# A change to a kernel

A Trainium2 kernel in Tile for eight cores. Each change is traced through the code before it is run; then its result is given, and at the end why.

## The inputs

From the reference program:

~~~python
kernel_name = 'mk_flamingo_gated_d1_seqx_r4_51d8a4'
~~~

The reference program's inputs, by name, type and shape, before any split over the cores:

~~~text
x: bfloat16 [16, 256, 256]
ctx_1024: bfloat16 [16, 256, 256]
g_xattn: bfloat16 [1]
g_ffn: bfloat16 [1]
L0_xattn_Wq: bfloat16 [256, 256]
L0_xattn_bq: bfloat16 [256]
L0_xattn_Wk: bfloat16 [256, 256]
L0_xattn_bk: bfloat16 [256]
L0_xattn_Wv: bfloat16 [256, 256]
L0_xattn_bv: bfloat16 [256]
L0_ffn_router_kernel_DE: bfloat16 [256, 8]
L0_ffn_kernel_gating_EDF: bfloat16 [8, 256, 512]
L0_ffn_kernel_up_EDF: bfloat16 [8, 256, 512]
L0_ffn_kernel_down_EFD: bfloat16 [8, 512, 256]
~~~

## The kernel

This version passes the check below.

~~~python
import concourse.bass as bass
import concourse.tile as tile
from concourse import mybir
F32 = mybir.dt.float32
BF16 = mybir.dt.bfloat16
AF = mybir.ActivationFunctionType
OP = mybir.AluOpType
AX = mybir.AxisListType
PSUM = bass.MemoryType.PSUM
P = 128
D = 256
H = 16
HD = 16
E = 8
F = 512
C = 128
EPS = 1e-5
def input_shard_spec():
    ax = ("core_a", "core_b", "hbm")
    return {"x": (ax, None, None), "ctx_1024": (ax, None, None)}
def kernel(tc, ins, outs):
    nc = tc.nc
    x, ctx = ins["x"], ins["ctx_1024"]
    out = outs[0]
    from contextlib import ExitStack
    I32 = mybir.dt.int32
    U32 = mybir.dt.uint32
    F16 = mybir.dt.float16
    ET = mybir.EngineType
    with ExitStack() as st:
        const = st.enter_context(tc.tile_pool(name="const", bufs=1))
        wpool = st.enter_context(tc.tile_pool(name="wpool", bufs=1))
        act = st.enter_context(tc.tile_pool(name="act", bufs=1))
        work = st.enter_context(tc.tile_pool(name="work", bufs=2))
        ps_m = st.enter_context(tc.tile_pool(name="ps_m", bufs=2, space=PSUM))
        ps_x = tc.tile_pool(name="ps_x", bufs=1, space=PSUM)
        ps_xp = ps_x.__enter__()
        def ctile(pool, shape, dt, name):
            return pool.tile(shape, dt, name=name, tag=name)
        def wtile(shape, dt, name, bufs=2):
            return work.tile(shape, dt, name=name, tag=name, bufs=bufs)
        def psum_m(shape, dt):
            return ps_m.tile(shape, dt, name="pm", tag="m")
        xbank = [ps_xp.tile([P, 512], F32, name=f"xb{i}", tag=f"xb{i}") for i in range(6)]
        xt = ctile(act, [P, 2, 2, D], BF16, "xt")
        ct = ctile(act, [P, 2, 2, D], BF16, "ct")
        brow = ctile(const, [1, 2, 2, 4, 32], BF16, "brow")
        bkrow = ctile(const, [1, D], BF16, "bkrow")
        gt = ctile(const, [P, 2], BF16, "gt")
        bvb = ctile(const, [P, D], BF16, "bvb")
        wr = ctile(const, [P, 2, E], BF16, "wr")
        w_in = {n: ctile(wpool, [P, 2, D], BF16, "raw" + n) for n in ("Wk", "Wq", "Wv")}
        wqp = ctile(wpool, [P, 2, 2, 8, 32], BF16, "wqp")
        wkT = ctile(wpool, [P, 2, D], BF16, "wkT")
        wvT = ctile(wpool, [P, 2, D], BF16, "wvT")
        ident = ctile(const, [P, P], BF16, "ident")
        mhalf = ctile(const, [P, 2], F32, "mhalf")
        va = ctile(act, [P, 2, 2, H, HD + 1], BF16, "va")
        tg = ctile(const, [P, 2], F32, "tg")
        dume = ctile(const, [P, 1], F32, "dume")
        warm = ctile(const, [P, 512], BF16, "warm")
        bqk = ctile(const, [P, 6], F32, "bqk")
        cT = ctile(act, [P, 2, 4, P], BF16, "cT")
        xnT = ctile(act, [P, 2, 4, P], BF16, "xnT")
        qT = ctile(act, [P, 2, 4, 2 * P], BF16, "qT")
        kT = ctile(act, [P, 2, 2, 2 * P], BF16, "kT")
        x1 = ctile(act, [P, 2, 2, D], F32, "x1")
        mine = ctile(act, [P, 2, 2, D], BF16, "mine")
        xb = ctile(act, [P, 2, 2, D], F32, "xb")
        tbv = ctile(const, [P, D], F32, "tbv")
        identf = ctile(const, [P, P], F32, "identf")
        onesf = ctile(const, [P, P], F32, "onesf")
        tri = ctile(const, [P, P], BF16, "tri")
        ones = ctile(const, [P, P], BF16, "ones")
        iotac = ctile(const, [P, C, E], BF16, "iotac")
        iota8 = ctile(const, [P, E], F32, "iota8")
        wrc = ctile(const, [P, 2, E], F32, "wrc")
        wrf = ctile(const, [P, 2, E], F32, "wrf")
        V, A, T, G = nc.vector, nc.scalar, nc.tensor, nc.gpsimd
        MS = tc.manual_schedule(engines={ET.PE, ET.Activation, ET.DVE, ET.Pool, ET.SP})
        MS.__enter__()
        def ldw(eng, n):
            eng.dma_start(out=w_in[n][:], in_=ins["L0_xattn_" + n].rearrange("(k p) d -> p k d", p=P))
        def ldx(b):
            nc.sync.dma_start(out=xt[:, b], in_=x[b].rearrange("(p j) d -> p j d", j=2))
        def ldc(b):
            nc.sync.dma_start(out=ct[:, b], in_=ctx[b].rearrange("(p j) d -> p j d", j=2))
        V.memset(warm[:], 1.0)
        V.memset(brow[:], 0.0)
        V.memset(wqp[:], 0.0)
        V.memset(dume[:], 0.0)
        ldx(0)
        ldw(A, "Wk")
        ldc(0)
        ldw(A, "Wq")
        G.memset(ident[:], 0.0)
        G.affine_select(out=ident[:], in_=ident[:], compare_op=OP.not_equal, fill=1.0, base=0,
                        pattern=[[-1, P]], channel_multiplier=1)
        G.memset(mhalf[:], -0.5)
        G.memset(va[:, :, :, :, HD:HD + 1], 1.0)
        G.tensor_copy(out=identf[:], in_=ident[:])
        G.memset(onesf[:], 1.0 / D)
        nc.sync.dma_start(out=bkrow[:], in_=ins["L0_xattn_bk"].rearrange("(o f) -> o f", o=1))
        bqv = ins["L0_xattn_bq"].rearrange("(o a r i) -> o r a i", o=1, r=2, i=HD)
        for par in range(2):
            nc.sync.dma_start(out=brow[:, par].rearrange("o g a i -> o (g a) i")[:, :, HD * par:HD * par + HD],
                              in_=bqv[:, par])
        A.activation(dume[:], dume[:], AF.Exp)
        ldw(nc.sync, "Wv")
        nc.sync.dma_start(out=gt[:, 0:1], in_=ins["g_xattn"][:].partition_broadcast(P))
        ldx(1)
        ldc(1)
        nc.sync.dma_start(out=bvb[:], in_=ins["L0_xattn_bv"][:].partition_broadcast(P))
        nc.sync.dma_start(out=wr[:], in_=ins["L0_ffn_router_kernel_DE"].rearrange("(k p) e -> p k e", p=P))
        nc.sync.dma_start(out=gt[:, 1:2], in_=ins["g_ffn"][:].partition_broadcast(P))
        wg, wu, wd = [], [], []
        for e in range(E):
            g_ = ctile(wpool, [P, 2, F], BF16, f"wg{e}")
            u_ = ctile(wpool, [P, 2, F], BF16, f"wu{e}")
            d_ = ctile(wpool, [P, 4, D], BF16, f"wd{e}")
            nc.sync.dma_start(out=g_[:], in_=ins["L0_ffn_kernel_gating_EDF"][e].rearrange("(k p) f -> p k f", p=P))
            nc.sync.dma_start(out=u_[:], in_=ins["L0_ffn_kernel_up_EDF"][e].rearrange("(k p) f -> p k f", p=P))
            nc.sync.dma_start(out=d_[:], in_=ins["L0_ffn_kernel_down_EFD"][e].rearrange("(k p) d -> p k d", p=P))
            wg.append(g_)
            wu.append(u_)
            wd.append(d_)
        def vcopy(out, in_):
            V.tensor_copy(out=out, in_=in_)
        def acopy(out, in_):
            A.copy(out=out, in_=in_)
        def ln_stats(srcs, tagp):
            n = len(srcs)
            mv = wtile([P, n, 2], F32, "mv" + tagp)
            bs = wtile([P, n, 6], F32, "bs" + tagp)
            for i, s in enumerate(srcs):
                V.bn_stats(out=bs[:, i], in_=s)
            for i, s in enumerate(srcs):
                V.bn_aggr(out=mv[:, i, :], in_=bs[:, i])
            ve = wtile([P, n], F32, "ve" + tagp)
            V.tensor_scalar(out=ve[:], in0=mv[:, :, 1], scalar1=EPS, scalar2=None, op0=OP.add)
            rs = wtile([P, n], F32, "rs" + tagp)
            G.tensor_tensor(out=rs[:], in0=ve[:], in1=mhalf[:, 0:n], op=OP.pow)
            return mv, rs
        def ln_apply(dst, srcs, mv, rs, eng=None):
            for j, s in enumerate(srcs):
                (eng or V).tensor_scalar(out=dst[:, j], in0=s, scalar1=mv[:, j, 0:1], scalar2=rs[:, j:j + 1],
                                op0=OP.subtract, op1=OP.mult)
        def w_transposes(n, dst, ev):
            pt = psum_m([P, 2, D], BF16)
            for dk in range(2):
                for ek in range(2):
                    T.transpose(out=pt[:, dk, ek * P:(ek + 1) * P], in_=w_in[n][:, ek, dk * P:(dk + 1) * P],
                                identity=ident[:])
            if n != "Wq":
                ev(out=dst[:], in_=pt[:])
            else:
                pv = pt[:].rearrange("p k (a r i) -> p k r a i", r=2, i=HD)
                for par in range(2):
                    ev(out=dst[:, :, par, :, HD * par:HD * par + HD], in_=pv[:, :, par])
        def xpose(src, b, dst, ev):
            pt = psum_m([P, 2, 2, P], BF16)
            for j in range(2):
                for dk in range(2):
                    T.transpose(out=pt[:, dk, j], in_=src[:, j, dk * P:(dk + 1) * P], identity=ident[:])
            ev(out=dst[:, :, 2 * b:2 * b + 2], in_=pt[:])
        def wq_of(dk, g):
            return wqp[:, dk, g // 2, 4 * (g % 2):4 * (g % 2) + 4].rearrange("p a i -> p (a i)")
        def wk_of(dk, g):
            return wkT[:, dk, g * P:(g + 1) * P]
        def proj(b, dst, w_of, src, bcol, alloc, g0, ng, engs):
            pp = alloc([P, ng, 2 * P], F32)
            for gg in range(ng):
                for dk in range(2):
                    T.matmul(pp[:, gg], lhsT=w_of(dk, g0 + gg), rhs=src[:, dk, 2 * b:2 * b + 2].rearrange("p j t -> p (j t)"),
                             start=(dk == 0), stop=(dk == 1))
            for gg in range(ng):
                g = g0 + gg
                bias = bqk[:, bcol + g:bcol + g + 1]
                if engs[gg] == "v":
                    V.tensor_scalar(out=dst[:, b, g], in0=pp[:, gg], scalar1=bias, scalar2=None, op0=OP.add)
                else:
                    A.activation(dst[:, b, g], pp[:, gg], AF.Identity, bias=bias)
        def vproj(b):
            pv = psum_m([P, 2, D], F32)
            for j in range(2):
                for dk in range(2):
                    T.matmul(pv[:, j], lhsT=cT[:, dk, 2 * b + j], rhs=wvT[:, dk], start=(dk == 0), stop=(dk == 1))
            V.tensor_scalar(out=va[:, b, :, :, 0:HD], in0=pv[:].rearrange("p j (h i) -> p j h i", h=H),
                            scalar1=tg[:, 0:1], scalar2=None, op0=OP.mult)
        for i in range(5):
            T.matmul(xbank[4][:], lhsT=warm[:, 0:P], rhs=warm[:], start=True, stop=True)
        def xtile(i, bf):
            t = xbank[i]
            return lambda shape, dt: t[:].rearrange("p (g t) -> p g t", g=2)[:, 0:shape[1]]
        mv0, rs0 = ln_stats([xt[:, 0, j] for j in range(2)], "1")
        w_transposes("Wk", wkT, vcopy)
        xpose(ct[:, 0], 0, cT, acopy)
        w_transposes("Wq", wqp, acopy)
        pb = psum_m([P, 6, 2], BF16)
        for g in range(4):
            T.transpose(out=pb[:, g, 0:1], in_=brow[:, g // 2, g % 2].rearrange("o a i -> o (a i)"), identity=ident[0:1, 0:1])
        for g in range(2):
            T.transpose(out=pb[:, 4 + g, 0:1], in_=bkrow[:, g * P:(g + 1) * P], identity=ident[0:1, 0:1])
        xn0 = wtile([P, 2, D], BF16, "xn")
        ln_apply(xn0, [xt[:, 0, j] for j in range(2)], mv0, rs0)
        vcopy(out=bqk[:], in_=pb[:, :, 0])
        proj(0, kT, wk_of, cT, 4, xtile(2, 0), 0, 2, "aa")
        xpose(xn0, 0, xnT, vcopy)
        w_transposes("Wv", wvT, acopy)
        proj(0, qT, wq_of, xnT, 0, xtile(0, 0), 0, 1, "a")
        proj(0, qT, wq_of, xnT, 0, xtile(1, 0), 2, 1, "v")
        proj(0, qT, wq_of, xnT, 0, psum_m, 1, 1, "v")
        proj(0, qT, wq_of, xnT, 0, psum_m, 3, 1, "v")
        A.activation(tg[:, 0:1], gt[:, 0:1], AF.Tanh)
        ps_x.__exit__(None, None, None)
        ps_o = st.enter_context(tc.tile_pool(name="ps_o", bufs=1, space=PSUM, reuse_waits="tile"))
        ps_s = tc.tile_pool(name="ps_s", bufs=2, space=PSUM, reuse_waits="tile")
        ps_sp = ps_s.__enter__()
        def psum_s(shape, dt=F32):
            return ps_sp.tile(shape, dt, name="sc", tag="sc")
        def psum_o(shape=(P, 2, 512)):
            return ps_o.tile(list(shape), F32, name="po", tag="po")
        mv1 = {"s": ln_stats([xt[:, 1, j] for j in range(2)], "1")}
        G.memset(tri[:], 1.0)
        G.affine_select(out=tri[:], in_=tri[:], compare_op=OP.is_gt, fill=0.0, base=0,
                        pattern=[[1, P]], channel_multiplier=-1)
        G.affine_select(out=tri[:], in_=tri[:], compare_op=OP.not_equal, fill=512.0, base=0,
                        pattern=[[-1, P]], channel_multiplier=1)
        G.memset(ones[:], 1.0)
        G.iota(iotac[:], pattern=[[1, C], [0, E]], base=0, channel_multiplier=0, allow_small_or_imprecise_dtypes=True)
        G.iota(iota8[:], pattern=[[1, E]], base=0, channel_multiplier=0, allow_small_or_imprecise_dtypes=True)
        po = {}
        def scores(b, hp):
            G_, t = divmod(hp, 4)
            par, a2 = divmod(t, 2)
            sc = psum_s([P, 2, 2, 2 * P])
            for kt in range(2):
                for i in range(2):
                    r = 32 * (2 * a2 + i)
                    T.matmul(sc[:, i, kt], lhsT=kT[r:r + 32, b, G_, kt * P:(kt + 1) * P],
                             rhs=qT[r:r + 32, b, 2 * par + G_, :], start=True, stop=True)
            pr = wtile([P, 2, 2, 2 * P], BF16, "pr", 6)
            A.activation(pr[:], sc[:], AF.Exp, scale=0.25)
            return pr
        def av(b, hp, pr):
            if hp == 0:
                po[b] = psum_o()
            pov = po[b][:, :, 0:H * (HD + 1)].rearrange("p j (h i) -> p j h i", h=H)
            G_, t = divmod(hp, 4)
            par, a2 = divmod(t, 2)
            for i in range(2):
                h = 8 * G_ + 2 * (2 * a2 + i) + par
                for j in range(2):
                    for kt in range(2):
                        T.matmul(pov[:, j, h], lhsT=pr[:, i, kt, j * P:(j + 1) * P], rhs=va[:, b, kt, h],
                                 start=(kt == 0), stop=(kt == 1))
        def attn_out(b):
            pov = po[b][:, :, 0:H * (HD + 1)].rearrange("p j (h i) -> p j h i", h=H)
            rl = wtile([P, 2, H], F32, "rl")
            V.reciprocal(out=rl[:], in_=pov[:, :, :, HD])
            at = wtile([P, 2, H, HD], F32, "at")
            V.tensor_tensor(out=at[:], in0=pov[:, :, :, 0:HD],
                            in1=rl[:].unsqueeze(3).to_broadcast([P, 2, H, HD]), op=OP.mult)
            V.tensor_tensor(out=x1[:, b], in0=at[:].rearrange("p j h i -> p j (h i)"), in1=xb[:, b], op=OP.add)
        def route_steps(b, big):
            R = {}
            def s0():
                ptf = psum_m([P, 2, 2, P], F32)
                for j in range(2):
                    for dk in range(2):
                        T.transpose(out=ptf[:, dk, j], in_=x1[:, b, j, dk * P:(dk + 1) * P], identity=identf[:])
                x1T = wtile([P, 2, 2, P], F32, "x1T")
                big(out=x1T[:], in_=ptf[:])
                R["x1T"] = x1T
                R["mv"], R["rs"] = ln_stats([x1[:, b, j] for j in range(2)], "2")
            def s1():
                pl = psum_m([P, 2, E], F32)
                for j in range(2):
                    for dk in range(2):
                        T.matmul(pl[:, j], lhsT=R["x1T"][:, dk, j], rhs=wrc[:, dk], start=(dk == 0), stop=(dk == 1))
                lg = wtile([P, 2, E], F32, "lg")
                vcopy(out=lg[:], in_=pl[:])
                mx = wtile([P, 2, 8], F32, "mx")
                ix = wtile([P, 2, 8], U32, "ix")
                for j in range(2):
                    V.max(out=mx[:, j], in_=lg[:, j])
                for j in range(2):
                    V.max_index(out=ix[:, j], in_max=mx[:, j], in_values=lg[:, j])
                ixf = wtile([P, 2, 2], F32, "ixf")
                vcopy(out=ixf[:], in_=ix[:, :, 0:2])
                E12 = wtile([P, 2, 2, E], F32, "E12")
                V.tensor_tensor(out=E12[:].rearrange("p j k e -> p (j k) e"),
                                in0=iota8[:].unsqueeze(1).to_broadcast([P, 4, E]),
                                in1=ixf[:].rearrange("p j k -> p (j k)").unsqueeze(2).to_broadcast([P, 4, E]),
                                op=OP.is_equal)
                m2 = wtile([P, 2, E], BF16, "m2")
                V.tensor_tensor(out=m2[:], in0=E12[:, :, 0], in1=E12[:, :, 1], op=OP.add)
                hi = wtile([P, 2, D], BF16, "hi")
                ln_apply(hi, [x1[:, b, j] for j in range(2)], R["mv"], R["rs"], G)
                zz = wtile([P, 2, 8], F32, "zz")
                G.tensor_tensor(out=zz[:], in0=mx[:], in1=mx[:, :, 0:1].to_broadcast([P, 2, 8]), op=OP.subtract)
                G.tensor_tensor(out=zz[:], in0=zz[:], in1=R["rs"][:].unsqueeze(2).to_broadcast([P, 2, 8]), op=OP.mult)
                R.update(m2=m2, E12=E12, hi=hi, zz=zz)
            def s2():
                m2 = R["m2"]
                pp = psum_m([P, 3, E], F32)
                T.matmul(pp[:, 0], lhsT=tri[:], rhs=m2[:, 0], start=True, stop=True)
                T.matmul(pp[:, 1], lhsT=ones[:], rhs=m2[:, 0], start=True, stop=False)
                T.matmul(pp[:, 1], lhsT=tri[:], rhs=m2[:, 1], start=False, stop=True)
                for j in range(2):
                    T.matmul(pp[:, 2], lhsT=ones[:], rhs=m2[:, j], start=(j == 0), stop=(j == 1))
                pos = wtile([P, 2, E], BF16, "pos")
                V.tensor_scalar(out=pos[:], in0=pp[:, 0:2], scalar1=-512.0, scalar2=None, op0=OP.add)
                nn = wtile([1, E], I32, "nn")
                V.tensor_scalar(out=nn[:], in0=pp[0:1, 2], scalar1=1.0, scalar2=float(C), op0=OP.max, op1=OP.min)
                S = wtile([P, 2, C, E], BF16, "S")
                for j in range(2):
                    V.tensor_tensor(out=S[:, j], in0=iotac[:], in1=pos[:, j].unsqueeze(1).to_broadcast([P, C, E]),
                                    op=OP.is_equal)
                R.update(pos=pos, nn=nn, S=S)
            def s3():
                tz = wtile([P, 2, 8], F32, "tz")
                A.activation(tz[:], R["zz"][:], AF.Tanh, scale=0.5)
                dn = wtile([P, 2, 8], F32, "dn")
                V.tensor_scalar(out=dn[:], in0=tz[:], scalar1=-1.0, scalar2=1.0, op0=OP.mult, op1=OP.add)
                V.reciprocal(out=dn[:], in_=dn[:])
                es = wtile([P, 2, 8], F32, "es")
                V.scalar_tensor_tensor(out=es[:], in0=tz[:], scalar=1.0, in1=dn[:], op0=OP.add, op1=OP.mult)
                p1 = wtile([P, 2], F32, "p1")
                V.tensor_reduce(out=p1[:], in_=es[:], axis=AX.X, op=OP.add)
                V.reciprocal(out=p1[:], in_=p1[:])
                dd = wtile([P, 2], F32, "dd")
                V.scalar_tensor_tensor(out=dd[:], in0=es[:, :, 1], scalar=-1.0, in1=p1[:], op0=OP.add, op1=OP.mult)
                R["dd"] = dd
            def s4():
                th = wtile([P, 2], F32, "th")
                A.activation(th[:], R["dd"][:], AF.Tanh, scale=-0.5)
                w12 = wtile([P, 2, 2], F32, "w12")
                G.tensor_scalar(out=w12[:, :, 0], in0=th[:], scalar1=0.5, scalar2=0.5, op0=OP.mult, op1=OP.add)
                G.tensor_scalar(out=w12[:, :, 1], in0=th[:], scalar1=-0.5, scalar2=0.5, op0=OP.mult, op1=OP.add)
                wa = wtile([P, 2, 2, E], F32, "wa")
                G.tensor_tensor(out=wa[:].rearrange("p j k e -> p (j k) e"),
                                in0=R["E12"][:].rearrange("p j k e -> p (j k) e"),
                                in1=w12[:].rearrange("p j k -> p (j k)").unsqueeze(2).to_broadcast([P, 4, E]),
                                op=OP.mult)
                wt = wtile([P, 2, E], BF16, "wt")
                G.tensor_tensor(out=wt[:], in0=wa[:, :, 0], in1=wa[:, :, 1], op=OP.add)
                R["wt"] = wt
            return R, [s0, s1, s2, s3, s4]
        def gather(R, eg, evs):
            if eg == 0:
                R["xg"] = wtile([P, 2, E, C], BF16, "xg")
            for m in range(2):
                pg = psum_m([P, 4, C], F32)
                for j in range(2):
                    T.matmul(pg[:], lhsT=R["hi"][:, j, m * P:(m + 1) * P],
                             rhs=R["S"][:, j, :, 4 * eg:4 * eg + 4].rearrange("p c e -> p e c"),
                             start=(j == 0), stop=(j == 1))
                evs[m](out=R["xg"][:, m, 4 * eg:4 * eg + 4], in_=pg[:])
        def slot_weights(R):
            pw = psum_m([P, E], F32)
            for e in range(E):
                for j in range(2):
                    T.matmul(pw[:, e:e + 1], lhsT=R["S"][:, j, :, e], rhs=R["wt"][:, j, e:e + 1],
                             start=(j == 0), stop=(j == 1))
            R["wsl"] = wtile([P, E], F32, "wsl")
            vcopy(out=R["wsl"][:], in_=pw[:])
        def scat_t(R, eg, ev):
            if eg == 0:
                R["ST"] = wtile([P, E, 2, P], BF16, "ST")
            pt = psum_m([P, 4, 2, P], BF16)
            for ei in range(4):
                for j in range(2):
                    T.transpose(out=pt[:, ei, j], in_=R["S"][:, j, :, 4 * eg + ei], identity=ident[:])
            ev(out=R["ST"][:, 4 * eg:4 * eg + 4], in_=pt[:])
        def load_counts(b, R):
            _, regs = nc.values_load_multi_w_load_instructions(
                R["nn"][0:1, 0:E], engines=[ET.PE], min_val=1, max_val=C,
                skip_runtime_bounds_check_because="clamped to [1, C] where it is computed")
            sh = [T.shape_register(8 * b + e) for e in range(E)]
            for q in range(2):
                T.move_shape(sh[4 * q:4 * q + 4], [[(1, regs[4 * q + i])] for i in range(4)])
            R["sh"] = sh
        def ffn_in(R, e, dyn=True):
            pgu = fbank[e % 2]
            for gu, w in ((0, wg), (1, wu)):
                for f in range(4):
                    for dk in range(2):
                        o, r = pgu[gu][:, f], R["xg"][:, dk, e]
                        if dyn:
                            o, r = o.shape_from_register(R["sh"][e]), r.shape_from_register(R["sh"][e])
                        T.matmul(o, lhsT=w[e][:, dk, f * P:(f + 1) * P], rhs=r, start=(dk == 0), stop=(dk == 1))
            sg = wtile([P, 4, C], BF16, "sg", 3)
            A.activation(sg[:], pgu[0][:], AF.Silu)
            hT = wtile([P, 4, C], BF16, "hT", 4)
            V.tensor_tensor(out=hT[:], in0=pgu[1][:], in1=sg[:], op=OP.mult)
            return hT
        def ffn_out(R, e, hT):
            if e == 0:
                R["ys"] = wtile([P, E, D], BF16, "ys")
            py = psum_m([P, D], F32)
            for f in range(4):
                T.matmul(py[:], lhsT=hT[:, f], rhs=wd[e][:, f], start=(f == 0), stop=(f == 3))
            A.activation(R["ys"][:, e], py[:], AF.Copy, scale=R["wsl"][:, e:e + 1])
        def scatter(R, e):
            if e == 0:
                R["pf"] = psum_o()
            for j in range(2):
                T.matmul(R["pf"][:, j, 0:D], lhsT=R["ST"][:, e, j], rhs=R["ys"][:, e], start=(e == 0), stop=(e == E - 1))
        def finish(b, R):
            for j in range(2):
                V.scalar_tensor_tensor(out=mine[:, b, j], in0=R["pf"][:, j, 0:D], scalar=tg[:, 1:2], in1=x1[:, b, j],
                                       op0=OP.mult, op1=OP.add)
        def b1_xn():
            mv1["xn"] = wtile([P, 2, D], BF16, "xn")
            ln_apply(mv1["xn"], [xt[:, 1, j] for j in range(2)], *mv1["s"])
        def xb_prep():
            G.tensor_scalar(out=tbv[:], in0=bvb[:], scalar1=tg[:, 0:1], scalar2=None, op0=OP.mult)
            for b in range(2):
                for j in range(2):
                    G.tensor_tensor(out=xb[:, b, j], in0=xt[:, b, j], in1=tbv[:], op=OP.add)
            G.tensor_copy(out=wrf[:], in_=wr[:])
        def router_centre():
            pwm = psum_m([P, E], F32)
            for dk in range(2):
                T.matmul(pwm[:], lhsT=onesf[:], rhs=wrf[:, dk], start=(dk == 0), stop=(dk == 1))
            V.tensor_tensor(out=wrc[:], in0=wrf[:], in1=pwm[:].unsqueeze(1).to_broadcast([P, 2, E]), op=OP.subtract)
        R0, r0 = route_steps(0, vcopy)
        R1, r1 = route_steps(1, acopy)
        def p1(dst, w_of, src, bcol, g0, n=1):
            return lambda: proj(1, dst, w_of, src, bcol, psum_m, g0, n, "vv")
        def dummy(b, n=1):
            def f():
                for _ in range(n):
                    T.matmul(po[b][:, 0, 272:512], lhsT=warm[:, 0:P], rhs=warm[:, 0:240], start=True, stop=True)
            return f
        fill = {
            0: [lambda: vproj(0), lambda: xpose(ct[:, 1], 1, cT, vcopy), xb_prep],
            1: [b1_xn],
            2: [lambda: xpose(mv1["xn"], 1, xnT, vcopy), p1(kT, wk_of, cT, 4, 0, 2)],
            4: [p1(qT, wq_of, xnT, 0, 0), p1(qT, wq_of, xnT, 0, 2)],
            6: [p1(qT, wq_of, xnT, 0, 1), p1(qT, wq_of, xnT, 0, 3)],
            8: [router_centre, lambda: vproj(1)],
            9: [lambda: attn_out(0)],
            12: [r0[0]],
            14: [r0[1]],
            15: [r0[2]],
        }
        avs = {2: (0,), 4: (1, 2), 6: (3, 4), 8: (5, 6), 9: (7,), 12: (8, 9, 10), 14: (11, 12)}
        prs = {}
        N = 16
        prs[0] = scores(0, 0)
        for p in range(N):
            if p + 1 < N:
                prs[p + 1] = scores((p + 1) // 8, (p + 1) % 8)
            if p == N - 2:
                A.activation(dume[:], dume[:], AF.Silu)
            for q in avs.get(p, ()):
                av(q // 8, q % 8, prs.pop(q))
            for f in fill.get(p, ()):
                f()
        av(1, 5, prs.pop(13))
        av(1, 6, prs.pop(14))
        av(1, 7, prs.pop(15))
        attn_out(1)
        ps_s.__exit__(None, None, None)
        ps_f = st.enter_context(tc.tile_pool(name="ps_f", bufs=1, space=PSUM, reuse_waits="tile"))
        fbank = [[ps_f.tile([P, 4, C], F32, name=f"f{i}{k}", tag=f"f{i}{k}") for k in range(2)] for i in range(2)]
        gather(R0, 0, (acopy, vcopy))
        gather(R0, 1, (acopy, vcopy))
        r0[3]()
        r0[4]()
        load_counts(0, R0)
        A.activation(tg[:, 1:2], gt[:, 1:2], AF.Tanh)
        RR = (R0, R1)
        mfill = {
            0: [lambda: scat_t(R0, 0, vcopy)],
            1: [r1[0], lambda: slot_weights(R0), lambda: scat_t(R0, 1, acopy)],
            3: [r1[1]],
            4: [r1[2]],
            6: [lambda: gather(R1, 0, (acopy, vcopy)), r1[3]],
            7: [lambda: gather(R1, 1, (acopy, vcopy)), r1[4], lambda: load_counts(1, R1)],
            8: [lambda: slot_weights(R1), lambda: scat_t(R1, 0, vcopy)],
            9: [lambda: scat_t(R1, 1, acopy)],
        }
        sfill = {11: (), 12: (8, 9)}
        hs = {}
        for s in range(2 * E + 3):
            if s < 2 * E:
                hs[s] = ffn_in(RR[s // E], s % E, s > 1)
            for f in mfill.get(s, ()):
                f()
            if 0 <= s - 2 < 2 * E:
                ffn_out(RR[(s - 2) // E], (s - 2) % E, hs.pop(s - 2))
            for q in sfill.get(s, (s - 3,) if s >= 3 else ()):
                scatter(RR[q // E], q % E)
                if q == E - 1:
                    finish(0, R0)
        finish(1, R1)
        MS.__exit__(None, None, None)
        from concourse.libnrt import ArmIdentity
        from concourse.kernels.custom_comms.operand import get_peer_info
        pa_of = {}
        for q in range(128):
            a = ArmIdentity(q, n=128)
            pa_of[a.logical] = a.pa
        every = ctile(act, [P, 2, 8, 512], BF16, "every")
        ov = out.rearrange("(r b) (p j) d -> b p r (j d)", b=2, j=2)
        with tc.collective(replica_groups=[list(range(8))], shared_outs=[every[:]], sems=2) as cc:
            for arm in tc.SwitchCoreId(engines=[ET.Pool, ET.SP], n=128):
                rank = arm.logical % 8
                base = arm.logical - rank
                if rank:
                    info = get_peer_info(arm.pa, pa_of[base])
                    for b in range(2):
                        cc.remote_dma(every[:, b, rank], mine[:, b].rearrange("p j d -> p (j d)"),
                                      remote_sem=cc.sems[b], pid=info.peer_pid, routing_id=info.peer_routing_id,
                                      dma_engine_mask=info.peer_dma_mask)
                else:
                    cc.wait_entry_barrier(synchronizes=[])
                    for b in range(2):
                        total = sum(bin(get_peer_info(pa_of[base + r], arm.pa).peer_dma_mask).count("1")
                                    for r in range(1, 8))
                        nc.sync.dma_start(out=ov[b][:, 0], in_=mine[:, b].rearrange("p j d -> p (j d)"))
                        cc.wait_inc(cc.sems[b], total, acquire=[every[:, b, 1:8]])
                        nc.sync.dma_start(out=ov[b][:, 1:8], in_=every[:, b, 1:8])
~~~

## The check

Each version is built for the chip and then run in the instruction-level simulator with its race detector on. The run must end, and the outputs must be finite and agree with the reference within bounds. A version can fail by a data race, a semaphore race, a deadlock, NaN or inf, wrong values, a read of memory that it has not written, or a refusal by the build. The simulator fills memory that was never written with NaN and refuses most reads of bytes that still belong to an earlier tile. Tile gives a tile its slot at its first write; tiles of one tag take their slots in the order in which the code first writes them, while other ready work may be reordered; a deadlock over slots is found when the kernel is built.

## Change 1, to the kernel above

~~~diff
--- before.py
+++ after.py
@@ -76,6 +76,10 @@
         iota8 = ctile(const, [P, E], F32, "iota8")
         wrc = ctile(const, [P, 2, E], F32, "wrc")
         wrf = ctile(const, [P, 2, E], F32, "wrf")
+        den = ctile(act, [P, 2, 2, H], F32, "den")
+        okm = ctile(act, [P, 1], BF16, "okm")
+        nraw = ctile(act, [1, 2, E], F32, "nraw")
+        code = ctile(act, [1, 1], I32, "code")
         V, A, T, G = nc.vector, nc.scalar, nc.tensor, nc.gpsimd
         MS = tc.manual_schedule(engines={ET.PE, ET.Activation, ET.DVE, ET.Pool, ET.SP})
         MS.__enter__()
@@ -262,6 +266,22 @@
             V.tensor_tensor(out=at[:], in0=pov[:, :, :, 0:HD],
                             in1=rl[:].unsqueeze(3).to_broadcast([P, 2, H, HD]), op=OP.mult)
             V.tensor_tensor(out=x1[:, b], in0=at[:].rearrange("p j h i -> p j (h i)"), in1=xb[:, b], op=OP.add)
+            V.tensor_copy(out=den[:, b], in_=pov[:, :, :, HD])
+        def range_check():
+            cl = wtile([P, 4 * H], F32, "cl")
+            dv = den[:].rearrange("p b j h -> p (b j h)")
+            V.tensor_scalar(out=cl[:], in0=dv, scalar1=1e-25, scalar2=1e25, op0=OP.max, op1=OP.min)
+            V.tensor_tensor(out=cl[:], in0=cl[:], in1=dv, op=OP.is_equal)
+            V.tensor_reduce(out=okm[:], in_=cl[:], axis=AX.X, op=OP.min)
+        def flags():
+            pk = psum_m([P, 1], F32)
+            T.matmul(pk[:], lhsT=ones[:], rhs=okm[:], start=True, stop=True)
+            f2 = wtile([1, 2], F32, "f2")
+            nm = wtile([1, 1], F32, "nm")
+            V.tensor_scalar(out=f2[:, 0:1], in0=pk[0:1, :], scalar1=P - 0.5, scalar2=2.0, op0=OP.is_lt, op1=OP.mult)
+            V.tensor_reduce(out=nm[:], in_=nraw[:].rearrange("o b e -> o (b e)"), axis=AX.X, op=OP.max)
+            V.tensor_scalar(out=f2[:, 1:2], in0=nm[:], scalar1=C + 0.5, scalar2=None, op0=OP.is_gt)
+            V.tensor_tensor(out=code[:], in0=f2[:, 0:1], in1=f2[:, 1:2], op=OP.add)
         def route_steps(b, big):
             R = {}
             def s0():
@@ -295,7 +315,7 @@
                                 op=OP.is_equal)
                 m2 = wtile([P, 2, E], BF16, "m2")
                 V.tensor_tensor(out=m2[:], in0=E12[:, :, 0], in1=E12[:, :, 1], op=OP.add)
-                hi = wtile([P, 2, D], BF16, "hi")
+                hi = wtile([P, 2, D], BF16, "hi", 4)
                 ln_apply(hi, [x1[:, b, j] for j in range(2)], R["mv"], R["rs"], G)
                 zz = wtile([P, 2, 8], F32, "zz")
                 G.tensor_tensor(out=zz[:], in0=mx[:], in1=mx[:, :, 0:1].to_broadcast([P, 2, 8]), op=OP.subtract)
@@ -312,6 +332,7 @@
                 pos = wtile([P, 2, E], BF16, "pos")
                 V.tensor_scalar(out=pos[:], in0=pp[:, 0:2], scalar1=-512.0, scalar2=None, op0=OP.add)
                 nn = wtile([1, E], I32, "nn")
+                V.tensor_copy(out=nraw[:, b], in_=pp[0:1, 2])
                 V.tensor_scalar(out=nn[:], in0=pp[0:1, 2], scalar1=1.0, scalar2=float(C), op0=OP.max, op1=OP.min)
                 S = wtile([P, 2, C, E], BF16, "S")
                 for j in range(2):
@@ -343,7 +364,7 @@
                                 in0=R["E12"][:].rearrange("p j k e -> p (j k) e"),
                                 in1=w12[:].rearrange("p j k -> p (j k)").unsqueeze(2).to_broadcast([P, 4, E]),
                                 op=OP.mult)
-                wt = wtile([P, 2, E], BF16, "wt")
+                wt = wtile([P, 2, E], BF16, "wt", 4)
                 G.tensor_tensor(out=wt[:], in0=wa[:, :, 0], in1=wa[:, :, 1], op=OP.add)
                 R["wt"] = wt
             return R, [s0, s1, s2, s3, s4]
@@ -477,7 +498,9 @@
             0: [lambda: scat_t(R0, 0, vcopy)],
             1: [r1[0], lambda: slot_weights(R0), lambda: scat_t(R0, 1, acopy)],
             3: [r1[1]],
+            2: [range_check],
             4: [r1[2]],
+            5: [flags],
             6: [lambda: gather(R1, 0, (acopy, vcopy)), r1[3]],
             7: [lambda: gather(R1, 1, (acopy, vcopy)), r1[4], lambda: load_counts(1, R1)],
             8: [lambda: slot_weights(R1), lambda: scat_t(R1, 0, vcopy)],
@@ -497,7 +520,157 @@
                 if q == E - 1:
                     finish(0, R0)
         finish(1, R1)
+        codev = nc.values_load(code[0:1, 0:1], min_val=0, max_val=3,
+                               skip_runtime_bounds_check_because="a sum of 2 * (0 or 1) and 0 or 1")
         MS.__exit__(None, None, None)
+        def stage_weights(e):
+            g_, u_, d_ = wtile([P, 2, F], BF16, "sw_g"), wtile([P, 2, F], BF16, "sw_u"), wtile([P, 4, D], BF16, "sw_d")
+            one = bass.ds(e, 1)
+            nc.sync.dma_start(out=g_[:], in_=ins["L0_ffn_kernel_gating_EDF"][one].rearrange("o (k p) f -> p (o k) f", p=P))
+            nc.sync.dma_start(out=u_[:], in_=ins["L0_ffn_kernel_up_EDF"][one].rearrange("o (k p) f -> p (o k) f", p=P))
+            nc.sync.dma_start(out=d_[:], in_=ins["L0_ffn_kernel_down_EFD"][one].rearrange("o (k p) d -> p (o k) d", p=P))
+            return g_, u_, d_
+        def swiglu(ws, xin, k):
+            pgu = fbank[k]
+            for gu in range(2):
+                for f in range(4):
+                    for dk in range(2):
+                        T.matmul(pgu[gu][:, f], lhsT=ws[gu][:, dk, f * P:(f + 1) * P], rhs=xin[:, dk],
+                                 start=(dk == 0), stop=(dk == 1))
+            sg = wtile([P, 4, C], BF16, "sg", 3)
+            A.activation(sg[:], pgu[0][:], AF.Silu)
+            hT = wtile([P, 4, C], BF16, "hT", 4)
+            V.tensor_tensor(out=hT[:], in0=pgu[1][:], in1=sg[:], op=OP.mult)
+            py = psum_m([P, D], F32)
+            for f in range(4):
+                T.matmul(py[:], lhsT=hT[:, f], rhs=ws[2][:, f], start=(f == 0), stop=(f == 3))
+            return py
+        def overflow(b, R):
+            mxn = wtile([1, 8], F32, "mxn")
+            mxi = wtile([1, 8], U32, "mxi")
+            V.max(out=mxn[:], in_=nraw[:, b])
+            V.max_index(out=mxi[:], in_max=mxn[:], in_values=nraw[:, b])
+            ni = wtile([1, 8], I32, "ni")
+            V.tensor_copy(out=ni[:], in_=mxn[:])
+            ei = wtile([1, 8], I32, "ei")
+            V.tensor_copy(out=ei[:], in_=mxi[:])
+            for k in range(3):
+                n = nc.values_load(ni[0:1, k:k + 1], min_val=0, max_val=2 * P,
+                                   skip_runtime_bounds_check_because="counts of 256 tokens")
+                with tc.If(n > C):
+                    e = nc.values_load(ei[0:1, k:k + 1], min_val=0, max_val=E - 1,
+                                       skip_runtime_bounds_check_because="index of one of E values")
+                    ws = stage_weights(e)
+                    pc = wtile([P, 2], F32, "pc")
+                    wc = wtile([P, 2], BF16, "wc")
+                    V.tensor_scalar(out=pc[:], in0=R["pos"][:, :, bass.ds(e, 1)].rearrange("p j o -> p (j o)"),
+                                    scalar1=-float(C), scalar2=None, op0=OP.add)
+                    V.tensor_copy(out=wc[:], in_=R["wt"][:, :, bass.ds(e, 1)].rearrange("p j o -> p (j o)"))
+                    S2 = wtile([P, 2, C], BF16, "S2")
+                    ST2 = wtile([P, 2, P], BF16, "ST2")
+                    xg2 = wtile([P, 2, C], BF16, "xg2")
+                    for j in range(2):
+                        V.tensor_scalar(out=S2[:, j], in0=iotac[:, :, 0], scalar1=pc[:, j:j + 1], scalar2=None,
+                                        op0=OP.is_equal)
+                    pg = psum_m([P, 2, C], F32)
+                    for m in range(2):
+                        for j in range(2):
+                            T.matmul(pg[:, m], lhsT=R["hi"][:, j, m * P:(m + 1) * P], rhs=S2[:, j],
+                                     start=(j == 0), stop=(j == 1))
+                    acopy(out=xg2[:], in_=pg[:])
+                    pw = psum_m([P, 1], F32)
+                    for j in range(2):
+                        T.matmul(pw[:], lhsT=S2[:, j], rhs=wc[:, j:j + 1], start=(j == 0), stop=(j == 1))
+                    ws2 = wtile([P, 1], F32, "ws2")
+                    vcopy(out=ws2[:], in_=pw[:])
+                    pt = psum_m([P, 2, P], BF16)
+                    for j in range(2):
+                        T.transpose(out=pt[:, j], in_=S2[:, j], identity=ident[:])
+                    vcopy(out=ST2[:], in_=pt[:])
+                    py = swiglu(ws, xg2, 0)
+                    ys2 = wtile([P, D], BF16, "ys2")
+                    A.activation(ys2[:], py[:], AF.Copy, scale=ws2[:, 0:1])
+                    pa = psum_m([P, 2, D], F32)
+                    for j in range(2):
+                        T.matmul(pa[:, j], lhsT=ST2[:, j], rhs=ys2[:], start=True, stop=True)
+                    for j in range(2):
+                        V.scalar_tensor_tensor(out=mine[:, b, j], in0=pa[:, j], scalar=tg[:, 1:2], in1=mine[:, b, j],
+                                               op0=OP.mult, op1=OP.add)
+        def safe_attention():
+            qv, kv = qT[:].rearrange("p b g t -> p (b g) t"), kT[:].rearrange("p b g t -> p (b g) t")
+            vv = va[:].rearrange("p b kt h i -> p kt b h i")
+            with tc.For_i(0, 2, 1) as b:
+                with tc.For_i(0, 2, 1) as par:
+                    for G_ in range(2):
+                        qc, kc = wtile([P, 2 * P], BF16, "qc"), wtile([P, 2 * P], BF16, "kc")
+                        vcopy(out=qc[:], in_=qv[:, bass.ds(b * 4 + par * 2 + G_, 1)].rearrange("p o t -> p (o t)"))
+                        vcopy(out=kc[:], in_=kv[:, bass.ds(b * 2 + G_, 1)].rearrange("p o t -> p (o t)"))
+                        for r4 in range(4):
+                            r = 32 * r4
+                            hd = 8 * G_ + 2 * r4 + par
+                            for j in range(2):
+                                ps = psum_m([P, 2 * P], F32)
+                                T.matmul(ps[:], lhsT=qc[r:r + 32, j * P:(j + 1) * P], rhs=kc[r:r + 32, :],
+                                         start=True, stop=True)
+                                nm = wtile([P, 1], F32, "rnm")
+                                V.tensor_reduce(out=nm[:], in_=ps[:], axis=AX.X, op=OP.max)
+                                V.tensor_scalar(out=nm[:], in0=nm[:], scalar1=-0.25, scalar2=None, op0=OP.mult)
+                                ex = wtile([P, 2, P], BF16, "rex")
+                                A.activation(ex[:], ps[:].rearrange("p (k t) -> p k t", k=2), AF.Exp, scale=0.25,
+                                             bias=nm[:, 0:1])
+                                pt = psum_m([P, 2, P], BF16)
+                                for kt in range(2):
+                                    T.transpose(out=pt[:, kt], in_=ex[:, kt], identity=ident[:])
+                                pT = wtile([P, 2, P], BF16, "rpT")
+                                vcopy(out=pT[:], in_=pt[:])
+                                pv = psum_m([P, HD + 1], F32)
+                                for kt in range(2):
+                                    T.matmul(pv[:], lhsT=pT[:, kt],
+                                             rhs=vv[:, kt, bass.ds(b, 1), bass.ds(hd, 1)].rearrange("p o q i -> p (o q i)"),
+                                             start=(kt == 0), stop=(kt == 1))
+                                rl = wtile([P, 1], F32, "rrl")
+                                V.reciprocal(out=rl[:], in_=pv[:, HD:HD + 1])
+                                xo = x1[:, bass.ds(b, 1), j, bass.ds(hd * HD, HD)].rearrange("p o i -> p (o i)")
+                                xi = xb[:, bass.ds(b, 1), j, bass.ds(hd * HD, HD)].rearrange("p o i -> p (o i)")
+                                V.scalar_tensor_tensor(out=xo, in0=pv[:, 0:HD], scalar=rl[:, 0:1], in1=xi,
+                                                       op0=OP.mult, op1=OP.add)
+        def dense_experts():
+            hiT = ctile(act, [P, 2, 2, 2, P], BF16, "hiT")
+            wts = ctile(act, [P, 2, 2, E], F32, "wts")
+            acc = ctile(act, [P, 2, 2, D], F32, "acc")
+            for b in range(2):
+                R, rs_ = route_steps(b, vcopy)
+                rs_[0]()
+                rs_[1]()
+                rs_[3]()
+                rs_[4]()
+                vcopy(out=wts[:, b], in_=R["wt"][:])
+                for j in range(2):
+                    pt = psum_m([P, 2, P], BF16)
+                    for dk in range(2):
+                        T.transpose(out=pt[:, dk], in_=R["hi"][:, j, dk * P:(dk + 1) * P], identity=ident[:])
+                    vcopy(out=hiT[:, b, j], in_=pt[:])
+            V.memset(acc[:], 0.0)
+            with tc.For_i(0, E, 1) as e:
+                ws = stage_weights(e)
+                we = wtile([P, 2, 2], F32, "we")
+                vcopy(out=we[:], in_=wts[:, :, :, bass.ds(e, 1)].rearrange("p b j o -> p b (j o)"))
+                for b in range(2):
+                    for j in range(2):
+                        py = swiglu(ws, hiT[:, b, j], j)
+                        V.scalar_tensor_tensor(out=acc[:, b, j], in0=py[:], scalar=we[:, b, j:j + 1],
+                                               in1=acc[:, b, j], op0=OP.mult, op1=OP.add)
+            for b in range(2):
+                for j in range(2):
+                    V.scalar_tensor_tensor(out=mine[:, b, j], in0=acc[:, b, j], scalar=tg[:, 1:2], in1=x1[:, b, j],
+                                           op0=OP.mult, op1=OP.add)
+        with tc.If(codev > 0):
+            with tc.If(codev < 2) as cmp:
+                overflow(0, R0)
+                overflow(1, R1)
+            with cmp.Else():
+                safe_attention()
+                dense_experts()
         from concourse.libnrt import ArmIdentity
         from concourse.kernels.custom_comms.operand import get_peer_info
         pa_of = {}
~~~

### Trace

1. Hunks in order.
 - New tiles in pool `act`: `den` [128,2,2,16] F32, `okm` [128,1] BF16, `nraw` [1,2,8] F32, `code` [1,1] I32.
 - `attn_out` gains a VectorE copy of the PSUM denominators into `den[:, b]`.
 - `range_check` and `flags` are new; `flags` takes one bank of tag "m" for `pk`.
 - Tags "hi" and "wt" grow from 2 to 4 slots.
 - `s2` copies `pp[0:1, 2]` into `nraw[:, b]`.
 - `mfill` gains keys 2 and 5.
 - `codev` is loaded before `MS.__exit__`.
 - After it come `stage_weights`, `swiglu`, `overflow`, `safe_attention`, `dense_experts`, and a runtime If with an Else ahead of the collective.

2. Space, in bytes per partition, each tile rounded to 32.
 - `const` 8288. `wpool` 3072+2048+2048+49152 = 56320.
 - `act`: 26752 before `every`, 16384 for `every`, new 256+32+64+32, then `hiT` 2048, `wts` 128, `acc` 4096. Sum 49792.
 - `work`, large tags: xn 2048, pr 12288, rl 256, at 4096, x1T 4096, hi 4096, S/xg/ST/ys 32768, sg 3072, hT 4096, sw_g/u/d 12288, eight 512-byte tags with 2 slots 8192, cl 512. Sum 87808. The small tags add about 3520.
 - Total about 205728, against 212992 for the 208 KiB that the Trainium skill's SBUF page calls usable on trn2. It fits, with about 7 KiB left.

3. PSUM. `ps_m` has 2 banks, `ps_o` one tile of 4 KiB (2 banks), `ps_f` four tiles of 2 KiB (4 banks): 8 of 8. The new "m" tiles are at most `pa` [128,2,256] F32 = 2048 bytes, one bank. No new PSUM pool is opened.

4. The `den` copy. `V.tensor_copy(out=den[:, b], in_=pov[:, :, :, HD])` reads [128,2,16] into [128,2,16]. Does the single "po" slot get overwritten first? The next `psum_o` tile of the tag gets its slot only after the accessors of the earlier one, and this copy is one more accessor. For b=0 it runs in `fill[9]`, and the `av(1, 0)` that takes the slot is at p=12. For b=1 it runs in `attn_out(1)`, before `R["pf"]` at s=3. No engine waits on something later in written order.

5. `range_check` at s=2. Both halves of `den` were written by `attn_out(0)` and `attn_out(1)`, before the FFN loop. `cl` is clamped, compared with `dv`, and min-reduced. All operands are in SBUF from partition 0, so the two SBUF inputs share a quadrant. The clamp leaves values in 1e-25..1e25 bit-identical, so equality gives 1.0, exact in BF16. Could the BF16 output of a `tensor_reduce` trip a precision check in the builder? The operation is `OP.min`, which picks an element and accumulates nothing; the printed lines show no rule against it. It remains a small exposure.

6. `flags` at s=5. `nraw[:, 0]` is written by `r0[2]` at p=15, `nraw[:, 1]` by `r1[2]` at s=4, and flags comes at s=5, so both halves exist. The key order in the dict (3 before 2) is irrelevant, because `mfill.get(s)` looks keys up. `pk` = sum over 128 partitions of `okm` = 128 when all pass. `is_lt 127.5` gives 0, times 2 gives 0. `nm` is the largest count, compared with 128.5. `code` is 0 with ordinary counts (512 choices over 8 experts, 64 on average). VectorE reads one PSUM input there, which is allowed.

7. Slot cycles for `pk`. In manual order PE reaches `pk` after the `ffn_out` of s=4 and the scatter of s=4. It waits for an earlier "m" tile, evacuated by ACT or DVE in instructions written earlier, and for `okm`, written at s=2. DVE then reads `pk` before anything at s=6. Every wait points backwards in written order, so there is no cycle.

8. `nraw` copy in `s2`: DVE reads `pp[0:1, 2]`, whose group ended with `stop=(j == 1)`, alongside the existing read for `nn`. Two reads on one engine, no new bank conflict.

9. `codev`. `nc.values_load(code[0:1, 0:1]...)` loads on the engines; it reads what `V.tensor_tensor(out=code[:]...)` wrote at s=5. Tile places the waits. All engines of a core see the same value, so they agree on the branch.

10. Slots for tiles that cross the branch. `overflow` reads `R0["hi"]`, `R1["hi"]`, `wt`, `pos`, so these stay held until the If. `dense_experts` writes two further `hi` and two further `wt` tiles: 4 in all, with 4 slots. `pos`, `nn`, `S` get no third tile, because `rs_[2]` is not called. `E12`, `mx`, `zz`, `x1T` have earlier accessors only in the main part, so their slots are free. Inside `overflow` the tiles `S2`, `ST2`, `xg2`, `pc`, `wc` are each made and used within one If. "m" tiles there: pg, pw, pt, py, pa, each evacuated before the tile two later needs its bank. No slot deadlock appears.

11. `safe_attention` indices. `qT` flat is b*4 + 2*par + G_, matching `2 * par + G_` in `scores`; `kT` flat b*2+G_; head 8*G_+2*r4+par with r = 32*r4 matches `h` in `av`. First trip: b=0, par=0, G_=0, r4=0 gives head 0. A middle trip: b=1, par=0, G_=1, r4=2 gives head 12. Last: 1,1,1,3 gives q block 7, k block 3, head 15. `x1` is rewritten as pv/l + `xb`, as in `attn_out`.

12. Rearranges with size-1 dims. `R["pos"][:, :, bass.ds(e, 1)].rearrange("p j o -> p (j o)")` merges step 8 count 2 with count 1. `vv[...]` "p o q i" merges a size-1 dim of another stride with 17 contiguous elements. Is the merge refused for a stride mismatch? Mathematically the result is one regular step in each case; the code of the rearrange is left out. Every dynamic slice of the new part leans on this form, so a refusal would be H. The weight load "o (k p) f -> p (o k) f" merges cleanly even by strides, as D*F = 2*128*F.

13. Operand legality in the branches. GpSimd touches no PSUM: `ln_apply(... G)` reads `x1`. PSUM writes are by TensorE only. `stage_weights` loads issue from SP without a cast. `acc` is zeroed before the loop, and `wts`, `hiT` are filled for both b before it. `V.max` on `nraw[:, b]` has 8 values, like `lg[:, j]`. Row tiles at r=0..96 write separate "m" tiles.

14. The collective. `mine` is written by `finish` and possibly in a branch; remote and local DMAs follow in written order, so Tile orders them. With `code` 0 neither branch runs and outputs equal the earlier version's; with code 1 the overflow only adds the dropped tokens (ranks 128..255 through `pc` = pos - 128).

15. Weighing. No race, uninitialised read, cycle or space fault was found. The riskiest new access is the cross-branch use of `hi` and `wt`, closed by `wtile([P, 2, D], BF16, "hi", 4)` and `wtile([P, 2, E], BF16, "wt", 4)`. What is left is a build refusal, over the size-1 rearranges or the BF16 min. The forecast is that the version passes.

Verdict before the run: it passes the check (chance of passing: 75 in 100).

### Result

The version passed the check.

## Why change 1 passed

A near version deadlocked:

~~~text
concourse.bass_interp.DeadlockException: Deadlock detected!
Tile po_1335 (needed by I-1336, InstMatmult from kernel.py::430) is waiting for a slot of tag 'po' (without tag= or offset=, a tile's tag is its name) of pool 'ps_o' (bufs=1); all of that tag's slots are held by po_958.
If the tiles on a line above must be live at the same time, raise bufs= for their tag or give some of them another tag.
Core 0, ins I-1337, InstMatmult from kernel.py::430 deadlocked waiting for instruction I-1336, InstMatmult from kernel.py::430 to start in instruction I-1337
[cut]
~~~

From that version to this one:

~~~diff
--- before.py
+++ after.py
@@ -316,5 +316,5 @@
                 m2 = wtile([P, 2, E], BF16, "m2")
                 V.tensor_tensor(out=m2[:], in0=E12[:, :, 0], in1=E12[:, :, 1], op=OP.add)
-                hi = wtile([P, 2, D], BF16, "hi")
+                hi = wtile([P, 2, D], BF16, "hi", 4)
                 ln_apply(hi, [x1[:, b, j] for j in range(2)], R["mv"], R["rs"], G)
                 zz = wtile([P, 2, 8], F32, "zz")
@@ -365,5 +365,5 @@
                                 in1=w12[:].rearrange("p j k -> p (j k)").unsqueeze(2).to_broadcast([P, 4, E]),
                                 op=OP.mult)
-                wt = wtile([P, 2, E], BF16, "wt")
+                wt = wtile([P, 2, E], BF16, "wt", 4)
                 G.tensor_tensor(out=wt[:], in0=wa[:, :, 0], in1=wa[:, :, 1], op=OP.add)
                 R["wt"] = wt
@@ -595,7 +595,6 @@
                         T.matmul(pa[:, j], lhsT=ST2[:, j], rhs=ys2[:], start=True, stop=True)
                     for j in range(2):
-                        V.scalar_tensor_tensor(out=x1[:, b, j], in0=pa[:, j], scalar=tg[:, 1:2], in1=x1[:, b, j],
+                        V.scalar_tensor_tensor(out=mine[:, b, j], in0=pa[:, j], scalar=tg[:, 1:2], in1=mine[:, b, j],
                                                op0=OP.mult, op1=OP.add)
-            finish(b, R)
         def safe_attention():
             qv, kv = qT[:].rearrange("p b g t -> p (b g) t"), kT[:].rearrange("p b g t -> p (b g) t")
~~~

The easiest break was the one "po" slot of `ps_o` (`bufs=1`). Four tiles pass through it: `po[0]`, `po[1]`, then `R["pf"]` for R0 and for R1. The R1 tile is first written at s=12 (`sfill` gives `(8, 9)`), after `finish(0, R0)` at s=10. That works only if `finish(0, R0)` is the last reader of R0's `pf`.

What keeps it right is that `overflow` adds to the finished result: `out=mine[:, b, j], in0=pa[:, j]` with `in1=mine[:, b, j]`. `mine` is an SBUF tile, and no line after `finish` touches `pf`.

The near version added into `x1` and called `finish(b, R)` again at the end of `overflow`. That read R0's `pf` after the whole FFN loop, so the slot stayed held while R1's first scatter matmul needed it. The message says po_1335, needed by I-1336, a matmul, waits for tag 'po', whose only slot is held by po_958. Counted down from the hunk that starts at line 365, line 430 is the `T.matmul(R["pf"][:, j, 0:D]` of `scatter`, so po_1335 is an `R["pf"]`. In the near version R0's `pf` is the only tile of the tag that is read again after the next one is first written, so po_958 is R0's `pf` and po_1335 R1's.

The message and the stated check give the first half of the deciding rule: a tag has `bufs` slots, and a tile takes one at its first write. The other half is how Tile releases a tile: it keeps its slot until its last accessor.

On a chip. No chip run of this version is shown, and a pass in the simulator leaves that open.

The trace in hindsight. Right forecast, but the line that mattered most was not examined. Step 4 followed the "po" slot only to R0's `pf` "at s=3" and never to R1's at s=12. Step 10 asked which tiles cross the branch and listed `hi`, `wt` and `pos` without noting that `pf` must not cross; step 14 saw only that overflow "adds the dropped tokens". Step 15 ranked `hi` and `wt` as the riskiest; the near message, as far as it is printed, names only 'po', so their need is not run on its own.

The space sum of step 2 recounts to 205728. Steps 5, 9 and 12 rested on left-out builder code. The result settles the doubts over the BF16 min and the size-1 rearranges as far as building goes.

To carry over. When a late branch reuses results of a pipelined loop, list every tile it still reads and check that each tag has enough slots for all tiles held until then, above all a PSUM tag with `bufs=1`.
